# A change to a kernel

A Trainium2 kernel in raw Bass for eight cores. Each change is traced through the code before it is run; then its result is given, and at the end why.

## The inputs

From the reference program:

~~~python
kernel_name = 'mk_seq_preln_d1_jaxref_1024_644334'
def setup_inputs(seed: int = 0):
    np.random.seed(seed)
    _w = jnp.asarray
    def _L0_attn_setup():
        import jax, jax.numpy as jnp
        import numpy as np
        B, S, D = (4, 4096, 1024)
        key = jax.random.key(seed)
        ks = jax.random.split(key, 7)
        scale = 1.0 / np.sqrt(D)
        return {'x': jax.random.normal(ks[0], (B, S, D), dtype=jnp.float32), 'Wk': jax.random.normal(ks[1], (D, D), dtype=jnp.float32) * scale, 'bk': jax.random.normal(ks[2], (D,), dtype=jnp.float32) * scale, 'Wv': jax.random.normal(ks[3], (D, D), dtype=jnp.float32) * scale, 'bv': jax.random.normal(ks[4], (D,), dtype=jnp.float32) * scale, 'Wq': jax.random.normal(ks[5], (D, D), dtype=jnp.float32) * scale, 'bq': jax.random.normal(ks[6], (D,), dtype=jnp.float32) * scale}
    _L0_attn_in = _L0_attn_setup()
    def _L0_ffn_setup():
        import jax, jax.numpy as jnp
        import numpy as np
        MODEL_DIM = 1024
        HIDDEN = 2048
        NUM_GROUPS = 2
        EXPERTS_PER_GP = 4
        NUM_EXPERTS = NUM_GROUPS * EXPERTS_PER_GP
        TOP_K = 2
        B, T = (2, 2048)
        def _swiglu(x):
            a, b = jnp.split(x, 2, axis=-1)
            return jax.nn.silu(a) * b
        key = jax.random.key(seed)
        ks = jax.random.split(key, 7)
        s = 0.02
        return {'x': jax.random.normal(ks[0], (B, T, MODEL_DIM), jnp.float32), 'w_in': jax.random.normal(ks[1], (HIDDEN * 2, MODEL_DIM), jnp.float32) * s, 'w_out': jax.random.normal(ks[2], (MODEL_DIM, HIDDEN), jnp.float32) * s, 'w1': jax.random.normal(ks[3], (HIDDEN * 2, MODEL_DIM), jnp.float32) * s, 'w2': jax.random.normal(ks[4], (NUM_EXPERTS, MODEL_DIM, HIDDEN), jnp.float32) * s, 'wg': jax.random.normal(ks[5], (NUM_GROUPS, MODEL_DIM), jnp.float32) * s, 'we': jax.random.normal(ks[6], (NUM_EXPERTS, MODEL_DIM), jnp.float32) * s, 'gb': jnp.zeros((NUM_GROUPS,), jnp.float32), 'eb': jnp.zeros((NUM_EXPERTS,), jnp.float32)}
    _L0_ffn_in = _L0_ffn_setup()
    _d = {
        "L0_attn_x": _L0_attn_in["x"],
        "L0_attn_Wk": _L0_attn_in["Wk"],
        "L0_attn_bk": _L0_attn_in["bk"],
        "L0_attn_Wv": _L0_attn_in["Wv"],
        "L0_attn_bv": _L0_attn_in["bv"],
        "L0_attn_Wq": _L0_attn_in["Wq"],
        "L0_attn_bq": _L0_attn_in["bq"],
        "L0_ffn_w_in": _L0_ffn_in["w_in"],
        "L0_ffn_w_out": _L0_ffn_in["w_out"],
        "L0_ffn_w1": _L0_ffn_in["w1"],
        "L0_ffn_w2": _L0_ffn_in["w2"],
        "L0_ffn_wg": _L0_ffn_in["wg"],
        "L0_ffn_we": _L0_ffn_in["we"],
        "L0_ffn_gb": _L0_ffn_in["gb"],
        "L0_ffn_eb": _L0_ffn_in["eb"],
    }
    _x0 = _d["L0_attn_x"]
    _d["L0_attn_x"] = jax.random.normal(jax.random.fold_in(jax.random.key(seed), 1), (4, 8192, 1024), dtype=_x0.dtype)
    del _x0
    return _d
~~~

## The kernel

This version passes the check below. Parts that the changes do not touch are left out, as marked.

~~~python
import math
from collections import deque
from contextlib import ExitStack
import numpy as np
import ml_dtypes
import concourse.bass as bass
import concourse.mybir as mybir
from concourse.bass_utils import run_bass_kernel_spmd
F32 = mybir.dt.float32
BF16 = mybir.dt.bfloat16
I32 = mybir.dt.int32
ALU = mybir.AluOpType
ACTF = mybir.ActivationFunctionType
AX = mybir.AxisListType
BF = ml_dtypes.bfloat16
D = 1024
HID = 2048
NE = 8
NCORES = 8
BIG = 1e30
SB0 = 16640
C0 = 1.0 / 32.0
CLASSES = ((0, 1), (0, 2), (0, 3), (1, 3), (1, 2), (2, 3),
           (4, 5), (4, 6), (4, 7), (5, 7), (5, 6), (6, 7))
def _chunkmaj(a, p=128):
    R, C = a.shape
    return np.ascontiguousarray(
        a.reshape(R // p, p, C).transpose(1, 0, 2).reshape(p, (R // p) * C)
    )
def _make_consts():
    N = D
    j = np.arange(512, dtype=np.float64)
    f = np.concatenate([np.arange(0, 512, 2), np.arange(1, 512, 2)]).astype(np.float64)
    ang = 2.0 * np.pi * np.outer(j, f) / N
    cosm = np.cos(ang)
    sinm = np.sin(ang)
    alt = np.where(np.arange(N) % 2 == 0, 1.0, -1.0)
    ft = np.zeros((512, N), dtype=np.float64)
    ft[:, 0:256] = cosm[:, 0:256]
    ft[:, 256:512] = -sinm[:, 0:256]
    ft[:, 256] = alt[0:512]
    ft[:, 512:768] = cosm[:, 256:512]
    ft[:, 768:1024] = -sinm[:, 256:512]
    n_ = np.arange(512, dtype=np.float64)
    angn = 2.0 * np.pi * np.outer(f, n_) / N
    g = np.zeros((N, 512), dtype=np.float64)
    c = 1.0 / (N * math.sqrt(D))
    g[0, :] = c
    g[1:512, :] = math.sqrt(2.0) * np.cos(angn[1:512, :]) * c
    g[512, :] = alt[0:512] * c
    g[513:1024, :] = -math.sqrt(2.0) * np.sin(angn[1:512, :]) * c
    return {
        "ft": _chunkmaj(ft.astype(np.float32).astype(BF)),
        "gmat": _chunkmaj(g.astype(np.float32).astype(BF)),
        "ident": np.eye(128, dtype=np.float32),
        "ltri": np.triu(np.ones((128, 128), dtype=np.float32)),
    }
def _pieces_16(w):
    a = w.reshape(16, 128, 8, 128)
    return np.ascontiguousarray(a.transpose(0, 3, 2, 1).reshape(16, 128, 1024))
def build_nc(T=4096, TP=4096):
    assert T == 4096 and TP == 4096
    NT = T // 128
    NPT = TP // 128
    nc = bass.Bass("TRN2", target_bir_lowering=False)
    x_d = nc.dram_tensor("x", [T, D], F32, kind="ExternalInput")
    xp_d = nc.dram_tensor("xp", [TP, D], F32, kind="ExternalInput")
    mask_d = nc.dram_tensor("mask", [128, 1], F32, kind="ExternalInput")
    wk_d = nc.dram_tensor("Wk", [128, 8 * D], F32, kind="ExternalInput")
    wv_d = nc.dram_tensor("Wv", [128, 8 * D], F32, kind="ExternalInput")
    wq_d = nc.dram_tensor("Wq", [128, 8 * D], F32, kind="ExternalInput")
    bk_d = nc.dram_tensor("bk", [128, 8], F32, kind="ExternalInput")
    bv_d = nc.dram_tensor("bv", [128, 8], F32, kind="ExternalInput")
    bq_d = nc.dram_tensor("bq", [128, 8], F32, kind="ExternalInput")
    ft_d = nc.dram_tensor("ft", [128, 4 * D], BF16, kind="ExternalInput")
    gm_d = nc.dram_tensor("gmat", [128, 8 * 512], BF16, kind="ExternalInput")
    id_d = nc.dram_tensor("ident", [128, 128], F32, kind="ExternalInput")
    lt_d = nc.dram_tensor("ltri", [128, 128], F32, kind="ExternalInput")
    wia_d = nc.dram_tensor("w_inT_a", [16, 128, D], F32, kind="ExternalInput")
    wib_d = nc.dram_tensor("w_inT_b", [16, 128, D], F32, kind="ExternalInput")
    w1a_d = nc.dram_tensor("w1T_a", [16, 128, D], F32, kind="ExternalInput")
    w1b_d = nc.dram_tensor("w1T_b", [16, 128, D], F32, kind="ExternalInput")
    wo_d = nc.dram_tensor("w_outT", [128, 16 * D], F32, kind="ExternalInput")
    w2_d = nc.dram_tensor("w2T", [NE, 128, 16 * D], F32, kind="ExternalInput")
    wg_d = nc.dram_tensor("wgT", [128, 80], F32, kind="ExternalInput")
    gb_d = nc.dram_tensor("gbeb", [128, 10], F32, kind="ExternalInput")
    out_d = nc.dram_tensor("out", [T, D], F32, kind="ExternalOutput")
    x1s_d = nc.dram_tensor("x1s", [T, D], F32)
    hi_d = nc.dram_tensor("hi_s", [T, D], BF16)
    hs_d = nc.dram_tensor("hs_s", [NT, 128, 16, 128], BF16)
    y0_d = nc.dram_tensor("y0_s", [T, D], F32)
    rec_d = nc.dram_tensor("rec_s", [T, 16], F32)
    PE, DVE, ACT, SP, PL = nc.tensor, nc.vector, nc.scalar, nc.sync, nc.gpsimd
    with ExitStack() as glob:
        sem = lambda name: glob.enter_context(nc.semaphore(name))
        def at(name, kb, shape, dt):
            return nc.alloc_sbuf_tensor_at(name, shape, dt, offset=SB0 + int(kb * 1024))
        cofs = [204 * 1024]
        def cst(name, shape, dt):
            n = shape[1] * (2 if dt == BF16 else 4)
            o = cofs[0]
            cofs[0] += (n + 31) // 32 * 32
            assert SB0 + cofs[0] <= 229368
            return nc.alloc_sbuf_tensor_at(name, shape, dt, offset=SB0 + o)
        id_b = cst("id_b", [128, 128], BF16)
        lt_b = cst("lt_b", [128, 128], BF16)
        one_b = cst("one_b", [128, 128], BF16)
        e127 = cst("e127", [128, 128], BF16)
        mask_f = cst("mask_f", [128, 1], F32)
        bcol = cst("bcol", [128, 24], F32)
        bsd = cst("bsd", [128, 24], F32)
        wsum = cst("wsum", [128, 24], F32)
        vsd = cst("vsd", [128, 24], F32)
        m2c = cst("m2c", [128, 4], F32)
        negc = cst("negc", [128, 1], F32)
        posc = cst("posc", [128, 1], F32)
        eps_c = cst("eps_c", [128, 1], F32)
        wg_b = cst("wg_b", [128, 80], BF16)
        gbb = cst("gbb", [128, 10], F32)
        stats = cst("stats", [128, 12], F32)
        aggr = cst("aggr", [128, 8], F32)
        rcol = cst("rcol", [128, 8], F32)
        nrm = cst("nrm", [128, 4], F32)
        qsc = cst("qsc", [128, 4], F32)
        st2 = cst("st2", [128, 12], F32)
        ag2 = cst("ag2", [128, 4], F32)
        rc2 = cst("rc2", [128, 4], F32)
        fl = cst("fl", [128, 8], I32)
        code = cst("code", [128, 4 * NT], I32)
        pos_i = cst("pos_i", [128, NT], I32)
        tok_i = cst("tok_i", [128, NT], I32)
        P = [glob.enter_context(nc.psum_tensor(f"P{i}", [128, D], F32)) for i in range(4)]
        hiT = at("hiT", 0, [128, 8 * T], BF16)
        hiT3 = hiT.ap().rearrange("p (dc n) -> p dc n", dc=8)
        s_cst = sem("s_cst")
        s_ini = sem("s_ini")
        CST = 128
        DVE.memset(one_b[:, :], 1.0)
        DVE.memset(eps_c[:, :], 1e-5)
        DVE.memset(negc[:, :], -C0)
        DVE.memset(posc[:, :], C0)
        DVE.drain()
        DVE.engine_nop().then_inc(s_ini, 1)
        ACT.wait_ge(s_ini, 1)
        PE.wait_ge(s_ini, 1)
        s_ft = sem("s_ft")
        s_gm = sem("s_gm")
        s_w = [sem(f"s_w{i}") for i in range(3)]
        sv_ge = sem("sv_ge")
        sc_w = sem("sc_w")
        sv_w = sem("sv_w")
        st_mt = sem("st_mt")
        sv_mt = sem("sv_mt")
        st_o = sem("st_o")
        sc_cc = sem("sc_cc")
        sx = [sem(f"sx{i}") for i in range(6)]
        cnt_sp = {0: 0, 1: 0, 2: 0, 3: 0}
        ld_need = {}
        ss = [sem(f"ss{i}") for i in range(2)]
        st_f = sem("st_f")
        sc_f = sem("sc_f")
        sv_td = sem("sv_td")
        sv_st = sem("sv_st")
        sc_ln = sem("sc_ln")
        sv_ln = sem("sv_ln")
        st_xT = sem("st_xT")
        sc_xT = sem("sc_xT")
        st_k = sem("st_k")
        st_v = sem("st_v")
        st_q = sem("st_q")
        sc_k = sem("sc_k")
        sc_v = sem("sc_v")
        sc_cq = sem("sc_cq")
        sv_kv = sem("sv_kv")
        sv_cr = sem("sv_cr")
        st_m = sem("st_m")
        sc_m = sem("sc_m")
        sv_m = sem("sv_m")
        st_cm = sem("st_cm")
        sv_q1 = sem("sv_q1")
        sc_nm = sem("sc_nm")
        sv_sc = sem("sv_sc")
        sc_ap = sem("sc_ap")
        st_qT = sem("st_qT")
        sc_qT = sem("sc_qT")
        st_id = sem("st_id")
        sv_x1 = sem("sv_x1")
        sv_l2 = sem("sv_l2")
        sc_l2 = sem("sc_l2")
        sv_hi = sem("sv_hi")
        st_hT = sem("st_hT")
        sc_hT = sem("sc_hT")
        s_hst = [sem(f"s_hst{i}") for i in range(2)]
        with ExitStack() as stA:
            wtk_b = at("wtk_b", 64, [128, 8 * D], BF16)
            wtv_b = at("wtv_b", 80, [128, 8 * D], BF16)
            wtq_b = at("wtq_b", 96, [128, 8 * D], BF16)
            ps_tr, ps_kv, ps_q, ps_id = P
            psA16 = ps_tr[:, 0:512].bitcast(BF16)
            psB16 = ps_tr[:, 512:1024].bitcast(BF16)
            xf = at("xf", 144, [128, 4 * D], F32)
            xln_b = at("xln_b", 160, [128, 2 * D], BF16)
            xT_b = at("xT_b", 164, [128, 2 * D], BF16)
            cqs_b = at("cqs_b", 142, [128, D], BF16)
            with ExitStack() as stF:
                ftb = at("ftb", 112, [128, 4 * D], BF16)
                wch = at("wch", 120, [128, 6 * D], F32)
                wc_b = [at(f"wc{i}_b", 160 + 16 * i, [128, 8 * D], BF16) for i in range(2)]
                m_sb = at("m_sb", 176, [128, 8 * D], BF16)
                hh = at("hh", 168, [128, 2 * 4 * 512], BF16)
                junk = at("junk", 192, [128, 2 * D], BF16)
                zero_b = at("zero_b", 200, [128, 512], BF16)
# ... lines 213 to 218 left out
                def wsrc(p, k):
                    return wch[:, (p % 3 * 2 + k) * D:(p % 3 * 2 + k + 1) * D]
                def w_load(p):
                    if p >= 3:
                        PL.wait_ge(sv_w, p - 2)
                    w, jp = divmod(p, 4)
                    for k in range(2):
                        c = jp + 4 * k
                        PL.dma_start(wsrc(p, k), w_ds[w].ap()[:, c * D:(c + 1) * D]
                                     ).then_inc(s_w[p % 3], 16)
                def w_sum(p):
                    ACT.wait_ge(s_w[p % 3], 32 * (p // 3 + 1))
                    for k in range(2):
                        ai = ACT.activation(junk[:, k * D:(k + 1) * D], wsrc(p, k), ACTF.Identity, scale=-1.0 / D,
                                            accum_out=wsum[:, 2 * p + k:2 * p + k + 1])
                    ACT.drain()
                    ACT.nop().then_inc(sc_w, 1)
# ... lines 236 to 273 left out
                def fold_evac(g, ps):
                    w, dc = divmod(g, 8)
                    ACT.wait_ge(st_f, g + 1)
                    dst = wts[w][:, dc * D:(dc + 1) * D].rearrange("p (r e k) -> p e r k", r=2, e=2)
                    src = ps.ap().rearrange("p (e r k) -> p e r k", r=2, e=2)
                    ACT.activation(dst, src, ACTF.Identity,
                                   scale=math.sqrt(2.0) if w == 0 else 1.0).then_inc(sc_f, 1)
# ... lines 281 to 295 left out
                GTOT = NPT + NT
# ... lines 297 to 300 left out
                def xsrc(g):
                    return xf[:, (g % 4) * D:(g % 4 + 1) * D]
                def sp_load(g):
                    if g >= 4:
                        SP.wait_ge(*(done[g - 4] if g - 4 < NPT else (sv_td, g - 3 - NPT)))
                    ap = xp_t[g] if g < NPT else x_t[g - NPT]
                    s = sx[g % 4]
                    cnt_sp[g % 4] += 16
                    ld_need[g] = (s, cnt_sp[g % 4])
                    SP.dma_start(xsrc(g), ap).then_inc(s, 16)
                def d_stats(g):
                    DVE.wait_ge(*ld_need[g])
                    if g >= 4 and done[g - 4][0] is sc_ap:
                        DVE.wait_ge(*done[g - 4])
                    DVE.bn_stats(stats[:, 0:6], xsrc(g)[:, 0:512])
                    DVE.bn_stats(stats[:, 6:12], xsrc(g)[:, 512:1024])
                    DVE.drain()
                    DVE.bn_aggr(aggr[:, 2 * (g % 4):2 * (g % 4) + 2], stats[:, :])
                    DVE.drain()
                    DVE.engine_nop().then_inc(sv_st, 1)
# ... lines 321 to 377 left out
                BANK = [P[i // 2][:, (i % 2) * 512:(i % 2 + 1) * 512] for i in range(8)]
                STREAM = ((0, 0, 512, 0, 0), (0, 512, 1024, 1, 0), (1, 128, 640, 2, 0),
# ... lines 380 to 382 left out
                REST = ((5, 640, 1024, 7, 0), (7, 896, 1024, 7, 384))
# ... lines 384 to 395 left out
                def gram_evac(eng, part):
                    r, a, b, k, o = part
                    f = ACT.copy if eng is ACT else DVE.tensor_copy
                    return f(m_sb[:, r * D + a:r * D + b], BANK[k][:, o:o + b - a])
                def gram_tr(r, k):
                    b = BANK[k].bitcast(BF16)
                    for q in range(r + 1, 8):
                        mi = PE.transpose(b[:, (q - r - 1) * 128:(q - r) * 128],
                                          m_sb[:, r * D + q * 128:r * D + (q + 1) * 128], id_b[:, :])
                    mi.then_inc(st_mt, 1)
                    DVE.wait_ge(st_mt, r + 1)
                    DVE.tensor_copy(
                        m_sb.ap().rearrange("p (q n) -> p q n", q=8)[:, r + 1:8, r * 128:(r + 1) * 128],
                        b[:, 0:(7 - r) * 128].rearrange("p (q n) -> p q n", n=128)).then_inc(sv_mt, 1)
# ... lines 410 to 421 left out
                def a_evacX(t):
                    ACT.wait_ge(st_xT, t + 1)
                    if t >= 2:
                        ACT.wait_ge(st_v, 2 * (t - 1))
                    ACT.copy(xT_b[:, (t % 2) * D:(t % 2 + 1) * D], ps_kv[:, :]).then_inc(sc_xT, 1)
                def _pj(ps, xt, wt, dc, h):
                    return PE.matmul(ps[:, 512 * h:512 * (h + 1)],
                                     xt[:, dc * 128:(dc + 1) * 128],
                                     wt[:, dc * D + 512 * h: dc * D + 512 * (h + 1)],
                                     start=(dc == 0), stop=(dc == 7))
                def p_projK(t):
                    PE.wait_ge(sc_xT, t + 1)
                    xt = xT_b[:, (t % 2) * D:(t % 2 + 1) * D]
                    for dc in range(8):
                        for h in range(2):
                            mi = _pj(ps_kv, xt, wtk_b, dc, h)
                    mi.then_inc(st_k, 1)
                def p_projQ(t, h):
                    if t >= 1 and h == 0:
                        PE.wait_ge(sc_cq, t)
                    xt = xT_b[:, (t % 2) * D:(t % 2 + 1) * D]
                    for dc in range(8):
                        mi = _pj(ps_q, xt, wtq_b, dc, h)
                    if h == 1:
                        mi.then_inc(st_q, 1)
                def a_evacK(t):
                    ACT.wait_ge(st_k, t + 1)
                    if t >= 1:
                        ACT.wait_ge(sv_kv, t)
                    ACT.copy(kvs_b[:, 0:D], ps_kv[:, :]).then_inc(sc_k, 1)
                def p_projV(t):
# ... lines 453 to 456 left out
                    elif t >= 2:
                        PE.wait_ge(sv_x1, t - 1)
                    xt = xT_b[:, (t % 2) * D:(t % 2 + 1) * D]
                    for h in range(2):
# ... lines 461 to 463 left out
                def a_evacV(t, h):
                    ACT.wait_ge(st_v, 2 * t + h + 1)
                    ACT.copy(kvs_b[:, D + 512 * h:D + 512 * (h + 1)],
                             ps_id[:, 512 * h:512 * (h + 1)]).then_inc(sc_v, 1)
# ... lines 468 to 488 left out
                def d_products(t):
                    DVE.wait_ge(sc_v, 2 * t + 1)
                    if t >= 2:
                        DVE.wait_ge(st_cm, t - 1)
                    cmul(kv_b[:, (t % 2) * D:(t % 2 + 1) * D],
                         kvs_b[:, 0:D], kvs_b[:, D:2 * D], (sc_v, 2 * t + 2))
                    DVE.engine_nop().then_inc(sv_kv, 1)
# ... lines 496 to 511 left out
                def a_evacC(t):
                    ACT.wait_ge(st_cm, t + 1)
                    if t >= 1:
                        ACT.wait_ge(sv_q1, t)
                    ACT.copy(cqs_b[:, 0:D], ps_tr[:, :]).then_inc(sc_cc, 1)
                def a_evacQ(t):
                    ACT.wait_ge(st_q, t + 1)
                    if t >= 1:
                        ACT.wait_ge(sv_q1, t)
                    ACT.copy(cq2_b[:, :], ps_q[:, :]).then_inc(sc_cq, 1)
                def d_queried(t):
                    DVE.wait_ge(sc_cc, t + 1)
                    DVE.wait_ge(sc_cq, t + 1)
                    if t >= 1:
                        DVE.wait_ge(sc_nm, t)
                        DVE.wait_ge(st_qT, t)
                    cmul(qd_b[:, :], cqs_b[:, 0:D], cq2_b[:, :], conj=True)
                    DVE.engine_nop().then_inc(sv_q1, 1)
                def a_norm(t):
                    ACT.wait_ge(sv_q1, t + 1)
                    if t >= 1:
                        ACT.wait_ge(sv_sc, t)
                    ACT.activation(sq_f[:, :], qd_b[:, :], ACTF.Square, accum_out=nrm[:, 0:1])
                def a_norm2(t):
                    ACT.drain()
                    ACT.activation(nrm[:, 1:2], nrm[:, 0:1], ACTF.Ln)
                    ACT.drain()
                    ACT.activation(nrm[:, 2:3], nrm[:, 1:2], ACTF.Exp, scale=0.5)
                    ACT.drain()
                    ACT.nop().then_inc(sc_nm, 1)
                def d_qsc(t):
                    r = 2 * (t % 2)
                    DVE.wait_ge(sc_nm, t + 1)
                    DVE.tensor_scalar(nrm[:, 3:4], nrm[:, 2:3], 1e-9, None, ALU.add)
                    DVE.drain()
                    DVE.reciprocal(qsc[:, r:r + 1], nrm[:, 3:4])
                    DVE.drain()
                    DVE.tensor_scalar(qsc[:, r + 1:r + 2], qsc[:, r:r + 1], -1.0, None, ALU.mult)
                    DVE.drain()
                    DVE.engine_nop().then_inc(sv_sc, 1)
                def p_trQ(t):
                    PE.wait_ge(sv_q1, t + 1)
                    PE.wait_ge(sc_cq, t + 1)
                    for cc in range(8):
                        mi = PE.transpose(psA16[:, cc * 128:(cc + 1) * 128],
                                          qd_b[:, cc * 128:(cc + 1) * 128], id_b[:, :])
                    mi.then_inc(st_qT, 1)
                def a_evacQn(t):
                    ACT.wait_ge(st_qT, t + 1)
                    if t >= 1:
                        ACT.wait_ge(st_id, t)
                    ACT.copy(qT_b[:, :], psA16).then_inc(sc_qT, 1)
                def p_idft(t):
# ... lines 565 to 569 left out
                    else:
                        PE.wait_ge(sv_x1, t)
                    for h in range(2):
                        for i, fc in enumerate((0, 1, 4, 5)):
# ... lines 574 to 579 left out
                def d_x1(t):
# ... lines 581 to 598 left out
                    DVE.drain()
                    DVE.engine_nop().then_inc(sv_x1, 1)
                    DVE.engine_nop().then_inc(sv_td, 1)
                SP.wait_ge(s_w[0], 32)
# ... lines 603 to 605 left out
                def ln_step():
                    pt = ntile[0]
                    ntile[0] += 1
                    sp_load(pt + 3)
                    if pt in on_act:
                        a_lnapply(pt)
                    else:
                        d_apply(pt)
                    d_stats(pt + 2)
                    if pt + 1 not in on_act:
                        a_lnexp(pt + 1)
                def fold_w(w):
                    for g in range(8 * w, 8 * w + 8):
                        if g >= 4:
                            PE.wait_ge(sc_f, g - 3)
                        fold(g, P[g % 4])
                def evac2(i):
                    for g in (2 * i, 2 * i + 1):
                        fold_evac(g, P[g % 4])
# ... lines 625 to 695 left out
                def osum(dc):
                    PE.wait_ge(sv_m, dc + 1)
                    q = (dc % 2) * 2048
                    for j in range(4):
                        mi = PE.matmul(acc_ps[j], one_b[:, :], hh[:, q + j * 512:q + (j + 1) * 512],
                                       start=(dc == 0), stop=(dc == 7))
                    mi.then_inc(st_o, 1)
# ... lines 703 to 732 left out
            def d_st2(t):
                r = t % 2
                x1 = x1_sb[:, r * D:(r + 1) * D]
                DVE.bn_stats(st2[:, 0:6], x1[:, 0:512])
                DVE.bn_stats(st2[:, 6:12], x1[:, 512:1024])
                DVE.drain()
                DVE.bn_aggr(ag2[:, 2 * r:2 * r + 2], st2[:, :])
                DVE.drain()
                DVE.engine_nop().then_inc(sv_l2, 1)
            def a_ln2(t):
                r = t % 2
                ACT.wait_ge(sv_l2, t + 1)
                if t >= 2:
                    ACT.wait_ge(sv_hi, t - 1)
                ACT.activation(rc2[:, 2 * r + 1:2 * r + 2], ag2[:, 2 * r + 1:2 * r + 2],
                               ACTF.Ln, bias=eps_c[:, 0:1])
                ACT.drain()
                ACT.activation(rc2[:, 2 * r:2 * r + 1], rc2[:, 2 * r + 1:2 * r + 2],
                               ACTF.Exp, scale=-0.5)
                ACT.drain()
                ACT.nop().then_inc(sc_l2, 1)
            def d_hi(t):
                r = t % 2
                DVE.wait_ge(sc_l2, t + 1)
                if t >= 2:
                    DVE.wait_ge(s_hst[r], 16 * (t // 2))
                    DVE.wait_ge(st_hT, t - 1)
                DVE.tensor_scalar(hi_b[r][:, :], x1_sb[:, r * D:(r + 1) * D],
                                  ag2[:, 2 * r:2 * r + 1], rc2[:, 2 * r:2 * r + 1],
                                  ALU.subtract, ALU.mult)
                DVE.drain()
                DVE.engine_nop().then_inc(sv_hi, 1)
            def p_trH(t, bank=psB16):
                PE.wait_ge(sv_hi, t + 1)
                PE.wait_ge(sc_cq, min(t + 2, NT))
                r = t % 2
                for cc in range(8):
                    mi = PE.transpose(bank[:, cc * 128:(cc + 1) * 128],
                                      hi_b[r][:, cc * 128:(cc + 1) * 128],
                                      id_b[:, :])
                mi.then_inc(st_hT, 1)
            def a_evacH(t, bank=psB16):
                ACT.wait_ge(st_hT, t + 1)
                ACT.copy(hiT3[:, :, t * 128:(t + 1) * 128],
                         bank.rearrange("p (dc n) -> p dc n", dc=8)).then_inc(sc_hT, 1)
            def sp_hi(t):
                r = t % 2
                SP.wait_ge(sv_hi, t + 1)
                SP.dma_start(hi_t[t], hi_b[r][:, :]).then_inc(s_hst[r], 16)
            def sp_x1(t):
                SP.wait_ge(sv_x1, t + 1)
                SP.dma_start(x1s_t[t, :, :], x1_sb[:, (t % 2) * D:(t % 2 + 1) * D]
                             ).then_inc(ss[t % 2], 16)
            p_trX(0)
            a_evacX(0)
            p_projK(0)
            a_evacK(0)
            p_projQ(0, 0)
            p_projQ(0, 1)
            p_projV(0)
            a_evacV(0, 0)
            a_evacV(0, 1)
            d_products(0)
            for t in range(NT - 1):
                g = NPT + t
                if g + 3 < GTOT:
                    sp_load(g + 3)
                p_cum(t)
                a_evacC(t)
                p_trX(t + 1)
                a_evacX(t + 1)
                if t >= 1:
                    p_idft(t - 1)
                a_evacQ(t)
                p_projK(t + 1)
                p_projV(t + 1)
                p_projQ(t + 1, 0)
                if g + 2 < GTOT:
                    d_stats(g + 2)
                    a_lnapply(g + 2)
                if t >= 1:
                    d_qsc(t - 1)
                    d_x1(t - 1)
                    d_st2(t - 1)
                    sp_x1(t - 1)
                d_queried(t)
                a_evacK(t + 1)
                if t >= 1:
                    a_ln2(t - 1)
                    d_hi(t - 1)
                    sp_hi(t - 1)
                a_evacV(t + 1, 0)
                a_evacV(t + 1, 1)
                a_norm(t)
                if t >= 1:
                    p_trH(t - 1)
                    a_evacH(t - 1)
                p_trQ(t)
                a_evacQn(t)
                a_norm2(t)
                p_projQ(t + 1, 1)
                d_products(t + 1)
        s_wi = [sem(f"s_wi{i}") for i in range(4)]
        s_wo = sem("s_wo")
        st_s1 = sem("st_s1")
        sc_sil = sem("sc_sil")
        sv_g1 = sem("sv_g1")
        st_y = sem("st_y")
        sv_y = sem("sv_y")
        s_xl = [sem(f"s_xl{i}") for i in range(4)]
        s_yo = [sem(f"s_yo{i}") for i in range(4)]
        st_rt = sem("st_rt")
        sv_rt = sem("sv_rt")
        sc_rt = sem("sc_rt")
        sp_io = sem("sp_io")
        s_rec = sem("s_rec")
        s_rs = sem("s_rs")
        s_ga = [sem(f"s_ga{i}") for i in range(3)]
        st_sT = sem("st_sT")
        sc_sT = sem("sc_sT")
        s_hso = [sem(f"s_hso{i}") for i in range(2)]
        s_hg = [sem(f"s_hg{i}") for i in range(8)]
        s_hs = [sem(f"s_hs{i}") for i in range(4)]
        s_we = [sem(f"s_we{e}") for e in range(NE)]
        sv_t = sem("sv_t")
        s_emp = [sem(f"s_emp{j}") for j in range(4)]
        s_ful = [sem(f"s_ful{j}") for j in range(4)]
        s_fre = [sem(f"s_fre{j}") for j in range(4)]
        s_sc = [sem(f"s_sc{i}") for i in range(4)]
        s_ag = [sem(f"s_ag{i}") for i in range(4)]
        gT = at("gT", 64, [128, 16 * 2048], BF16)
        wo_b = at("wo_b", 128, [128, 16 * D], BF16)
        x1r = at("x1r", 160, [128, 4 * D], F32)
        gat = at("gat", 176, [128, 3 * D], BF16)
        recs = at("recs", 182, [128, NT * 16], F32)
        wir = at("wir", 184, [128, 4 * 2 * D], BF16)
        WS = (4 * D, 6 * D, 0, 2 * D)
        sil = at("sil", 200, [128, 4 * 512], BF16)
        hst = [at(f"hst{i}", 64 + 16 * i, [128, NT * 256], BF16) for i in range(2)]
        wR = at("wR", 0, [128, 160 * 512], BF16)
        hsr = at("hsr", 64, [128, 4 * 2048], BF16)
        acc = at("acc", 160, [128, 4 * D], F32)
        SLOT = [128 * 512, 96 * 512, 0, 32 * 512]
        rofs = [160 * 1024, 176 * 1024]
        def rtile(name, n, dt=F32, late=0):
            o = rofs[late]
            rofs[late] += (n * (2 if dt == BF16 else 4) + 31) // 32 * 32
            assert rofs[late] <= (176, 182)[late] * 1024
            return nc.alloc_sbuf_tensor_at(name, [128, n], dt, offset=SB0 + o)
        def b3(t, k):
            return t.ap().rearrange("p (t k) -> p t k", k=k)
        def bc(ap, k):
            return ap.broadcast_to((128, NT, k))
        gl = b3(rtile("gl", NT * 10), 10)
        gd = rtile("gd", NT * 2)
        ge = rtile("ge", NT * 2)
        sel1 = b3(rtile("sel1", NT), 1)
        gmx = b3(rtile("gmx", NT), 1)
        gsm = b3(rtile("gsm", NT), 1)
        m8 = b3(rtile("m8", NT), 1)
        es = b3(rtile("es", NT), 1)
        c1 = b3(rtile("c1", NT), 1)
        pen = b3(rtile("pen", NT * 2), 2)
        outm = b3(rtile("outm", NT * 2), 2)
        msk_t = rtile("msk", NT * 8)
        eex_t = rtile("eex", NT * 8)
        p8 = b3(rtile("p8", NT * 8), 8)
        q_t = rtile("q", NT * 8)
        oh1_t = rtile("oh1", NT * 8)
        oh2_t = rtile("oh2", NT * 8)
        msk, eex, q8, oh1, oh2 = [b3(t, 8) for t in (msk_t, eex_t, q_t, oh1_t, oh2_t)]
        rec = b3(rtile("rec", NT * 16, late=1), 16)
        cls = rtile("cls", 12 * NT, BF16)
        tot = rtile("tot", 12 * NT)
        scn = rtile("scn", 12 * NT)
        posf = b3(rtile("posf", NT), 1)
        ind = rtile("ind", NT * 8, BF16, late=1)
        need = rtile("need", NT * 8, late=1)
        tmp = rtile("tmp", NT * 8, late=1)
        iotas = []
        tcol = rtile("tcol", 256, late=1)
        ones = rtile("ones", 12 * NT)
        desc = b3(rtile("desc", 8), 8)
        fe = rtile("fe", 8, late=1)
        bnd = PL.alloc_register("bnd")
        PL.reg_mov(bnd, T - 1)
        rq = deque()
        cnt = {"v": 0, "c": 0, "t": 0}
        def dv(f, hand=False):
            def run():
                i = f()
                DVE.drain()
                if hand:
                    DVE.engine_nop().then_inc(sv_rt, 1)
            rq.append(run)
            if hand:
                cnt["v"] += 1
            return cnt["v"]
        def build_routing():
            TT, TS, STT = DVE.tensor_tensor, DVE.tensor_scalar, DVE.scalar_tensor_tensor
            RX = AX.X
            def iota(pat, base, mult, n, dst):
                k = len(iotas)
                src = rtile(f"ii{k}", n, I32)
                iotas.append((pat, base, mult, n, src[:, :]))
                dv(lambda: DVE.tensor_copy(dst, src[:, :]))
            rec_f = rec.rearrange("p t k -> p (t k)")
            rq.append(lambda: DVE.wait_ge(st_hT, NT))
            for r in range(2):
                rq.append(lambda r=r: DVE.wait_ge(s_hst[r], 16 * (NT // 2)))
            rq.append(lambda: DVE.wait_ge(sp_io, 3))
            dv(lambda: DVE.memset(rec_f, 0.0))
            dv(lambda: DVE.memset(ones[:, :], 1.0))
            iota([[128, NT]], 0, 1, NT, rec[:, :, 0])
            iota([[1, NT], [0, 8]], 1, 0, 256, tcol[:, :])
            iota([[-1, 8]], 8, 0, 8, desc[:, 0, :])
            def first():
                DVE.wait_ge(st_rt, 1)
                return TT(gl, P[2][:, 0:320].rearrange("p (t k) -> p t k", k=10),
                          gbb.ap().rearrange("p (o k) -> p o k", o=1).broadcast_to((128, NT, 10)),
                          ALU.add)
            dv(first)
            dv(lambda: TT(sel1, gl[:, :, 1:2], gl[:, :, 0:1], ALU.is_gt))
            dv(lambda: TT(gmx, gl[:, :, 1:2], gl[:, :, 0:1], ALU.max))
            dv(lambda: TT(b3(gd, 2), gl[:, :, 0:2], bc(gmx, 2), ALU.subtract))
            dv(lambda: TS(pen[:, :, 0:1], sel1, -BIG, None, ALU.mult))
            dv(lambda: TS(pen[:, :, 1:2], sel1, 1.0, BIG, ALU.subtract, ALU.mult))
            dv(lambda: DVE.tensor_copy(outm[:, :, 0:1], sel1))
            dv(lambda: TS(outm[:, :, 1:2], sel1, -1.0, 1.0, ALU.mult, ALU.add))
            for g in range(2):
                dv(lambda g=g: TT(msk[:, :, 4 * g:4 * g + 4], gl[:, :, 2 + 4 * g:6 + 4 * g],
                                  bc(pen[:, :, g:g + 1], 4), ALU.add))
            dv(lambda: DVE.reduce_max(m8[:, :, 0], msk, axis=RX))
            h1 = dv(lambda: TT(msk, msk, bc(m8, 8), ALU.subtract), hand=True)
            def exps():
                ACT.wait_ge(sv_rt, h1)
                ACT.activation(ge[:, :], gd[:, :], ACTF.Exp)
                ACT.activation(eex_t[:, :], msk_t[:, :], ACTF.Exp)
                ACT.drain()
                ACT.nop().then_inc(sc_rt, 1)
                DVE.wait_ge(sc_rt, 1)
            rq.append(exps)
            ge3 = b3(ge, 2)
            dv(lambda: TT(gsm, ge3[:, :, 0:1], ge3[:, :, 1:2], ALU.add))
            dv(lambda: DVE.reduce_sum(es[:, :, 0], eex, axis=RX))
# ... lines 978 to 997 left out
            def prefix():
                PE.wait_ge(sv_rt, hp)
                PE.matmul(P[2][:, 512:896], lt_b[:, :], cls[:, :], start=True, stop=True)
                PE.matmul(P[3][:, 0:384], one_b[:, :], cls[:, :], start=True, stop=True
                          ).then_inc(st_rt, 1)
                DVE.wait_ge(st_rt, 2)
# ... lines 1004 to 1012 left out
            def scatter():
                PL.wait_ge(sv_rt, hs_)
                for t in range(NT):
                    PL.indirect_dma_start(
                        rec_d[:, :], bass.IndirectOffsetOnAxis(ap=pos_i[:, t:t + 1], axis=0),
                        rec[:, t, :], None, bounds_check=bnd, oob_is_err=True
                    ).then_inc(s_rec, 16)
                SP.wait_ge(s_rec, 16 * NT)
                SP.dma_start(b3(recs, 16), rec_d.ap().rearrange("(t p) k -> p t k", p=128)
                             ).then_inc(s_rs, 16)
# ... lines 1023 to 1029 left out
            def totals():
                PE.wait_ge(sv_rt, hn)
                PE.wait_ge(sv_y, 16)
                PE.matmul(P[3][:, 512:768], one_b[:, :], ind[:, :], start=True, stop=True
                          ).then_inc(st_rt, 1)
                DVE.wait_ge(st_rt, 3)
# ... lines 1036 to 1039 left out
            dv(lambda: STT(code3, need3[:, :, 4:8], 2.0, need3[:, :, 0:4], ALU.mult, ALU.add))
            dv(lambda: TT(tmp[:, :], need[:, :], tcol[:, :], ALU.mult))
            dv(lambda: DVE.tensor_reduce(fe[:, 0:8], tmp.ap().rearrange("p (t e) -> p e t", e=8),
                                         axis=RX, op=ALU.max))
            cnt["fin"] = dv(lambda: DVE.tensor_copy(fl[:, :], fe[:, :]), hand=True)
        def pump(n):
            for _ in range(n):
                if rq and rq[0] is not None:
                    rq.popleft()()
        build_routing()
        RFIN, RTOK, RPOS = cnt["fin"], cnt["tok"], cnt["pos"]
        def s1_end(gi):
            return 4 * (gi + 1) if gi < 32 else 128 + 8 * (gi - 31)
        def w_load(gi):
            s = gi % 4
            if gi >= 4:
                PL.wait_ge(st_s1, s1_end(gi - 4))
            hc = gi % 16
            pa, pb = (wia_d, wib_d) if gi < 32 else (w1a_d, w1b_d)
            PL.dma_start(wir[:, WS[s]: WS[s] + D], pa.ap()[hc]).then_inc(s_wi[s], 16)
            PL.dma_start(wir[:, WS[s] + D: WS[s] + 2 * D], pb.ap()[hc]).then_inc(s_wi[s], 16)
        def ab_banks(k):
            return [b[:, (k % 2) * 512:(k % 2 + 1) * 512] for b in (P[1:3] if k < 4 else P[0:2])]
        def ab_pe(gi, k, rhs, first):
            s = gi % 4
            pa, pb = ab_banks(k)
            if first:
                PE.wait_ge(s_wi[s], 32 * (gi // 4 + 1))
            if k >= 2:
                PE.wait_ge(sv_g1, k - 1)
            for dc in range(8):
                PE.matmul(pa, wir[:, WS[s] + dc * 128: WS[s] + (dc + 1) * 128], rhs(dc),
                          start=(dc == 0), stop=(dc == 7))
            for dc in range(8):
                mi = PE.matmul(pb, wir[:, WS[s] + D + dc * 128: WS[s] + D + (dc + 1) * 128],
                               rhs(dc), start=(dc == 0), stop=(dc == 7))
            mi.then_inc(st_s1, 1)
        def ab_act(k):
            sl = sil[:, (k % 4) * 512:(k % 4 + 1) * 512]
            ACT.wait_ge(st_s1, k + 1)
            ACT.activation(sl, ab_banks(k)[0], ACTF.Silu).then_inc(sc_sil, 1)
        def ab_dve(k, dst):
            DVE.wait_ge(sc_sil, k + 1)
            dst(sil[:, (k % 4) * 512:(k % 4 + 1) * 512], ab_banks(k)[1]).then_inc(sv_g1, 1)
        def ab_step(gi, k, rhs, dst, first):
            ab_pe(gi, k, rhs, first)
            ab_act(k)
            ab_dve(k, dst)
        def s_rhs(k):
            o = k // 64 * 2048 + k % 4 * 512
            return lambda dc: hiT[:, dc * T + o: dc * T + o + 512]
        def s_dst(k):
            go = k // 4 % 16 * 2048 + k % 4 * 512
            return lambda sl, pb: DVE.tensor_mul(gT[:, go:go + 512], sl, pb)
        def gates():
            PE.wait_ge(s_cst, CST)
            for t in range(NT):
                for dc in range(8):
                    mi = PE.matmul(P[2][:, 10 * t:10 * t + 10],
                                   hiT[:, dc * T + t * 128: dc * T + (t + 1) * 128],
                                   wg_b[:, dc * 10:(dc + 1) * 10],
                                   start=(dc == 0), stop=(dc == 7))
            mi.then_inc(st_rt, 1)
        x1t_d = x1s_d.ap().rearrange("(n p) d -> n p d", p=128)
        y0_t = y0_d.ap().rearrange("(n p) d -> n p d", p=128)
        def x1_load(m):
            s = m % 4
            if m >= 4:
                SP.wait_ge(s_yo[s], 16 * (m // 4))
            SP.dma_start(x1r[:, s * D:(s + 1) * D], x1t_d[m]).then_inc(s_xl[s], 16)
        def y_tile(m):
            ps = P[2 + m % 2]
            s = m % 4
            i = m % 16
            if m == 0:
                PE.wait_ge(s_wo, 32)
                PE.wait_ge(sv_rt, RPOS)
            if i == 0:
                PE.wait_ge(sv_g1, 64 * (m // 16 + 1))
            if m >= 2:
                PE.wait_ge(sv_y, m - 1)
            for hc in range(16):
                for h in range(2):
                    mi = PE.matmul(ps[:, 512 * h:512 * (h + 1)],
                                   gT[:, hc * 2048 + i * 128: hc * 2048 + (i + 1) * 128],
                                   wo_b[:, hc * D + 512 * h: hc * D + 512 * (h + 1)],
                                   start=(hc == 0), stop=(hc == 15))
            mi.then_inc(st_y, 1)
            DVE.wait_ge(st_y, m + 1)
            DVE.wait_ge(s_xl[s], 16 * (m // 4 + 1))
            DVE.tensor_add(x1r[:, s * D:(s + 1) * D], x1r[:, s * D:(s + 1) * D], ps[:, :]
                           ).then_inc(sv_y, 1)
            SP.wait_ge(sv_y, m + 1)
            SP.dma_start(y0_t[m], x1r[:, s * D:(s + 1) * D]).then_inc(s_yo[s], 16)
        def gather(t):
            s = t % 3
            if t >= 3:
                PL.wait_ge(st_sT, t - 2)
            PL.indirect_dma_start(
                gat[:, s * D:(s + 1) * D], None, hi_d[:, :],
                bass.IndirectOffsetOnAxis(ap=tok_i[:, t:t + 1], axis=0),
                bounds_check=bnd, oob_is_err=True).then_inc(s_ga[s], 16)
        def sorted_tr(t):
            s = t % 3
            b = P[t % 4 // 2][:, (t % 2) * 512:(t % 2 + 1) * 512].bitcast(BF16)
            PE.wait_ge(s_ga[s], 16 * (t // 3 + 1))
            if t == 0:
                PE.wait_ge(sv_g1, 128)
            if t >= 4:
                PE.wait_ge(sc_sT, t - 3)
            for cc in range(8):
                mi = PE.transpose(b[:, cc * 128:(cc + 1) * 128],
                                  gat[:, s * D + cc * 128: s * D + (cc + 1) * 128], id_b[:, :])
            mi.then_inc(st_sT, 1)
            ACT.wait_ge(st_sT, t + 1)
            ACT.copy(hiT3[:, :, t * 128:(t + 1) * 128],
                     b.rearrange("p (dc n) -> p dc n", dc=8)).then_inc(sc_sT, 1)
        PL.wait_ge(sv_cr, 1)
        for gi in range(2):
            w_load(gi)
        PL.wait_ge(sv_hi, NT)
        PL.wait_ge(st_id, NT)
        for pat, base, mult, n, dst in iotas:
            PL.iota(dst, pat, base=base, channel_multiplier=mult).then_inc(sp_io, 1)
        for r in range(2):
            PL.wait_ge(ss[r], 16 * (NT // 2))
            PL.wait_ge(s_hst[r], 16 * (NT // 2))
        w_load(2)
        for h2 in range(2):
            PL.dma_start(wo_b[:, h2 * 8 * D:(h2 + 1) * 8 * D],
                         wo_d.ap()[:, h2 * 8 * D:(h2 + 1) * 8 * D]).then_inc(s_wo, 16)
        z = NT - 1
        p_cum(z)
        a_evacC(z)
        p_idft(z - 1)
        a_evacQ(z)
        PE.wait_ge(sc_k, NT)
        PE.wait_ge(sc_cq, NT)
        PE.wait_ge(sc_hT, z - 1)
        ab_pe(0, 0, s_rhs(0), True)
        ab_pe(0, 1, s_rhs(1), False)
        d_qsc(z - 1)
        d_x1(z - 1)
        d_st2(z - 1)
        sp_x1(z - 1)
        ab_act(0)
        a_ln2(z - 1)
        ab_dve(0, s_dst(0))
        d_queried(z)
        d_hi(z - 1)
        sp_hi(z - 1)
        ab_act(1)
        a_norm(z)
        ab_dve(1, s_dst(1))
        ab_pe(0, 2, s_rhs(2), False)
        p_trH(z - 1)
        a_evacH(z - 1)
        p_trQ(z)
        a_evacQn(z)
        a_norm2(z)
        ab_act(2)
        d_qsc(z)
        ab_dve(2, s_dst(2))
        ab_pe(0, 3, s_rhs(3), False)
        p_idft(z)
        ab_act(3)
        ab_dve(3, s_dst(3))
        d_x1(z)
        d_st2(z)
        a_ln2(z)
        d_hi(z)
        sp_x1(z)
        sp_hi(z)
        PE.wait_ge(sc_qT, NT)
        PE.wait_ge(sc_hT, z)
        for c in range(2):
            for hc in range(16):
                gi = c * 16 + hc
                w_load(gi + 3)
                for nb in range(4):
                    k = gi * 4 + nb
                    if gi == 16 and nb == 0:
                        DVE.wait_ge(st_y, 16)
                    if gi >= 1:
                        ab_step(gi, k, s_rhs(k), s_dst(k), nb == 0)
                    if gi >= 2:
                        pump(2)
                if gi == 1:
                    PE.wait_ge(sv_g1, 4)
                    p_trH(NT - 1, P[2][:, 0:512].bitcast(BF16))
                    a_evacH(NT - 1, P[2][:, 0:512].bitcast(BF16))
                    PE.wait_ge(sc_hT, NT)
                    gates()
            pump(1000)
            if c == 0:
                rq.popleft()
                SP.wait_ge(sv_rt, RPOS)
                for m in range(3):
                    x1_load(m)
            else:
                PL.wait_ge(sv_rt, RTOK)
                for t in range(3):
                    gather(t)
            for i in range(16):
                m = c * 16 + i
                if m + 3 < NT:
                    x1_load(m + 3)
                y_tile(m)
                if c == 1:
                    for t in (2 * i, 2 * i + 1):
                        sorted_tr(t)
                        if t + 3 < NT:
                            gather(t + 3)
        def e_load(e):
            o = SLOT[e % 4]
            for h2 in range(2):
                PL.dma_start(wR[:, o + h2 * 8 * D: o + (h2 + 1) * 8 * D],
                             w2_d.ap()[e, :, h2 * 8 * D:(h2 + 1) * 8 * D]).then_inc(s_we[e], 16)
        def hs_load(t):
            s = t % 4
            if t >= 4:
                SP.wait_ge(sv_t, t - 3)
            if t % 4 == 0:
                SP.wait_ge(s_hg[t // 4], 16)
            SP.dma_start(hsr[:, s * 2048:(s + 1) * 2048],
                         hs_d.ap()[t].rearrange("p h n -> p (h n)")).then_inc(s_hs[s], 16)
        def acc_load(t):
            s = t % 4
            if t >= 4:
                PL.wait_ge(s_sc[s], 16 * (t // 4))
            PL.indirect_dma_start(
                acc[:, s * D:(s + 1) * D], None, y0_d[:, :],
                bass.IndirectOffsetOnAxis(ap=tok_i[:, t:t + 1], axis=0),
                bounds_check=bnd, oob_is_err=True).then_inc(s_ag[s], 16)
        PE.wait_ge(sc_sT, NT)
        for hc in range(16):
            gi = 32 + hc
            if gi + 3 < 48:
                w_load(gi + 3)
            if hc == 0:
                PL.wait_ge(st_y, NT)
                e_load(0)
                e_load(1)
            pr = hc // 2
            h3 = hst[pr % 2].ap().rearrange("p (t h n) -> p t h n", t=NT, h=2)
            for nb in range(8):
                k = 128 + hc * 8 + nb
                if hc == 0 and nb == 0:
                    DVE.wait_ge(st_y, NT)
                if hc % 2 == 0 and nb == 0 and pr >= 2:
                    DVE.wait_ge(s_hso[pr % 2], 16 * (pr // 2))
                r4 = lambda ap: ap.rearrange("p (t n) -> p t n", n=128)
                ab_step(gi, k, lambda dc: hiT[:, dc * T + nb * 512: dc * T + (nb + 1) * 512],
                        lambda sl, pb: DVE.tensor_mul(h3[:, nb * 4:nb * 4 + 4, hc % 2, :],
                                                      r4(sl), r4(pb)), nb == 0)
                if hc == 15:
                    SP.wait_ge(sv_g1, k + 1)
                    SP.dma_start(
                        hs_d.ap()[4 * nb:4 * nb + 4, :, 14:16, :].rearrange("t p h n -> p t (h n)"),
                        hst[1].ap().rearrange("p (t n) -> p t n", t=NT)[:, 4 * nb:4 * nb + 4, :]
                    ).then_inc(s_hg[nb], 16)
                    if nb == 4:
                        SP.wait_ge(s_hso[0], 64)
                        SP.wait_ge(s_hso[1], 48)
                        for t in range(3):
                            hs_load(t)
            if hc == 12:
                for s in range(4):
                    PL.wait_ge(s_yo[s], 16 * (NT // 4))
                for t in range(3):
                    acc_load(t)
            if hc % 2 == 1 and hc < 15:
                SP.wait_ge(sv_g1, 128 + 8 * (hc + 1))
                SP.dma_start(hs_d.ap()[:, :, hc - 1:hc + 1, :].rearrange("t p h n -> p t (h n)"),
                             hst[pr % 2].ap().rearrange("p (t n) -> p t n", t=NT)
                             ).then_inc(s_hso[pr % 2], 16)
        PL.wait_ge(st_s1, 256)
        e_load(2)
        e_load(3)
        for eng in (PE, DVE, PL):
            eng.wait_ge(sv_rt, RFIN)
        code_pe = [PE.alloc_register(f"code_pe{j}") for j in range(4)]
        code_dve = [DVE.alloc_register(f"code_dve{j}") for j in range(4)]
        last = [PL.alloc_register(f"last{j}") for j in range(4)]
        PL.reg_load(last, fl[0:1, 0:4])
        last_dve = [DVE.alloc_register(f"last_dve{j}") for j in range(4)]
        DVE.reg_load(last_dve, fl[0:1, 0:4])
        for j in range(4):
            DVE.engine_nop().then_inc(s_emp[j], 1)
        for j in range(4):
            with PL.If_eq(last[j], 0):
                PL.wait_ge(s_we[j], 32)
                e_load(4 + j)
            PL.end_ifs()
        def pe_visit(t, e):
            s, j = t % 4, e % 4
            PE.wait_ge(s_we[e], 32)
            PE.wait_ge(s_hs[s], 16 * (t // 4 + 1))
            PE.wait_ge(s_emp[j], 1)
            PE.nop().then_inc(s_emp[j], -1)
            for hc in range(16):
                for h in range(2):
                    mi = PE.matmul(P[j][:, 512 * h:512 * (h + 1)],
                                   hsr[:, s * 2048 + hc * 128: s * 2048 + (hc + 1) * 128],
                                   wR[:, SLOT[j] + hc * D + 512 * h: SLOT[j] + hc * D + 512 * (h + 1)],
                                   start=(hc == 0), stop=(hc == 15))
            mi.then_inc(s_ful[j], 1)
        def dve_visit(t, e):
            s, j = t % 4, e % 4
            DVE.wait_ge(s_ful[j], 1)
            DVE.engine_nop().then_inc(s_ful[j], -1)
            DVE.wait_ge(s_ag[s], 16 * (t // 4 + 1))
            a = acc[:, s * D:(s + 1) * D]
            DVE.scalar_tensor_tensor(a, P[j][:, :], recs[:, t * 16 + 1 + e: t * 16 + 2 + e], a,
                                     ALU.mult, ALU.add)
            DVE.drain()
            DVE.engine_nop().then_inc(s_emp[j], 1)
            if e < 4:
                with DVE.If_eq(last_dve[j], t + 1):
                    DVE.engine_nop().then_inc(s_fre[j], 1)
                DVE.end_ifs()
        def visits(eng, one, codes, t):
            eng.reg_load(codes, code[0:1, 4 * t:4 * t + 4])
            for j in range(4):
                with eng.If_ne(codes[j], 0):
                    with eng.If_ne(codes[j], 2):
                        one(t, j)
                    with eng.If_ne(codes[j], 1):
                        one(t, j + 4)
                    eng.end_ifs()
                eng.end_ifs()
        PE.wait_ge(sv_y, NT)
        PE.wait_ge(sv_g1, 256)
        for t in range(NT):
            if t + 3 < NT:
                hs_load(t + 3)
            visits(PE, pe_visit, code_pe, t)
            visits(DVE, dve_visit, code_dve, t)
# ... lines 1378 to 1391 left out
        for s in range(4):
            SP.wait_ge(s_sc[s], 16 * (NT // 4))
        for e in range(NE):
            SP.wait_ge(s_we[e], 32)
    return nc
def kernel(L0_attn_x, L0_attn_Wk, L0_attn_bk, L0_attn_Wv, L0_attn_bv,
# ... lines 1398 to 1400 left out
    T = S // 2
    xf = np.ascontiguousarray(np.asarray(L0_attn_x, dtype=np.float32)).reshape(Bsz * S, D)
    consts = _make_consts()
    def colmaj(v):
        return np.ascontiguousarray(np.asarray(v, dtype=np.float32).reshape(8, 128).T)
# ... lines 1406 to 1412 left out
    shared_w = {
# ... lines 1414 to 1422 left out
        "w2T": np.ascontiguousarray(np.stack(
            [_chunkmaj(np.ascontiguousarray(w2[e].T)) for e in range(NE)])),
        "wgT": _chunkmaj(np.ascontiguousarray(wgT)),
        "gbeb": np.ascontiguousarray(np.broadcast_to(np.concatenate(
# ... lines 1427 to 1448 left out
~~~

## The check

Each version is built for the chip and then run in the instruction-level simulator with its race detector on. The run must end, and the outputs must be finite and agree with the reference within bounds. A version can fail by a data race, a semaphore race, a deadlock, NaN or inf, wrong values, a read of memory that it has not written, or a refusal by the build. The simulator fills memory that was never written with NaN and refuses most reads of bytes that still belong to an earlier tile.

## Change 1, to the kernel above

~~~diff
--- before.py
+++ after.py
@@ -89,6 +89,7 @@
     hi_d = nc.dram_tensor("hi_s", [T, D], BF16)
     hs_d = nc.dram_tensor("hs_s", [NT, 128, 16, 128], BF16)
     y0_d = nc.dram_tensor("y0_s", [T, D], F32)
+    w2b_d = nc.dram_tensor("w2_s", [NE, 128, 16 * D], BF16)
     rec_d = nc.dram_tensor("rec_s", [T, 16], F32)
     PE, DVE, ACT, SP, PL = nc.tensor, nc.vector, nc.scalar, nc.sync, nc.gpsimd
     with ExitStack() as glob:
@@ -854,6 +855,7 @@
         s_hg = [sem(f"s_hg{i}") for i in range(8)]
         s_hs = [sem(f"s_hs{i}") for i in range(4)]
         s_we = [sem(f"s_we{e}") for e in range(NE)]
+        s_c2 = sem("s_c2")
         sv_t = sem("sv_t")
         s_emp = [sem(f"s_emp{j}") for j in range(4)]
         s_ful = [sem(f"s_ful{j}") for j in range(4)]
@@ -1157,6 +1159,15 @@
         PL.wait_ge(sv_cr, 1)
         for gi in range(2):
             w_load(gi)
+        for e in range(NE):
+            for h2 in range(2):
+                n = 2 * e + h2
+                if n >= 2:
+                    PL.wait_ge(sv_x1, 2 * n - 3)
+                    PL.wait_ge(s_c2, 16 * (n - 1))
+                PL.dma_start(w2b_d.ap()[e, :, h2 * 8 * D:(h2 + 1) * 8 * D],
+                             w2_d.ap()[e, :, h2 * 8 * D:(h2 + 1) * 8 * D]).then_inc(s_c2, 16)
+        PL.wait_ge(s_c2, 16 * 2 * NE)
         PL.wait_ge(sv_hi, NT)
         PL.wait_ge(st_id, NT)
         for pat, base, mult, n, dst in iotas:
@@ -1254,7 +1265,7 @@
             o = SLOT[e % 4]
             for h2 in range(2):
                 PL.dma_start(wR[:, o + h2 * 8 * D: o + (h2 + 1) * 8 * D],
-                             w2_d.ap()[e, :, h2 * 8 * D:(h2 + 1) * 8 * D]).then_inc(s_we[e], 16)
+                             w2b_d.ap()[e, :, h2 * 8 * D:(h2 + 1) * 8 * D]).then_inc(s_we[e], 16)
         def hs_load(t):
             s = t % 4
             if t >= 4:
~~~

### Trace

1. The diff, in order.
 - Hunk 1 adds the internal DRAM tensor `w2b_d`, `[NE, 128, 16 * D]`, BF16.
 - Hunk 2 adds one semaphore, `s_c2`.
 - Hunk 3 adds, on `PL`, sixteen DRAM-to-DRAM DMAs from `w2_d` (F32) to `w2b_d` (BF16). They are paced by `sv_x1` and `s_c2` and followed by a wait for `16 * 2 * NE`.
 - Hunk 4 makes `e_load` read `w2b_d` instead of `w2_d`. Its slots in `wR` and its `s_we[e]` increments stay as they are.

2. Space and names. `w2b_d` lies in DRAM, so no SBUF offset or PSUM bank moves. Its size is 8 * 128 * 16384 * 2 = 33,554,432 bytes. The printed semaphores number under the 256 on the core, of which some are reserved, and `s_c2` does not occur elsewhere in the printed lines. Its highest value is 256, which equals the highest waited value on `st_s1` and `sv_g1` (256), so the magnitude is already in use.

3. Legality of the cast. The source is F32 and the destination BF16, issued from `PL`. The Trainium skill's DMA page ties a casting DMA to the GpSimd software path, and that is the engine used. Each piece covers 128 rows of 8 * 1024 = 8192 contiguous elements, 32 KiB in and 16 KiB out per row. The old `e_load` moved the same row shape with the same cast into SBUF. Both slowest dimensions are 128, and no destination element is named twice.

4. Coverage and layout. For e = 0 the pieces write columns 0:8192 and 8192:16384. The same holds for e = 3 and for e = 7 (n = 14 and 15). Together they cover every element of `w2b_d`. `e_load(e)` reads the same index expression, `[e, :, h2 * 8 * D:(h2 + 1) * 8 * D]`, so no permutation enters. The matmul operand was rounded to BF16 before and is rounded to BF16 now, once in each case. The new `e_load` is BF16 to BF16 and needs no cast.

5. Can `e_load` read `w2b_d` before it is written? `PL.wait_ge(s_c2, 16 * 2 * NE)` asks for 256, and exactly 16 DMAs of 16 increments each exist. The full total means that all have landed. The first `e_load(0)` stands later in the same `PL` stream, after `PL.wait_ge(st_y, NT)`. The conditional `e_load(4 + j)` comes later still. The data dependence is closed by the wait for 256.

6. Does the `sv_x1` pacing deadlock? The waits are n = 2: `sv_x1 >= 1`; n = 3: 3; n = 8: 13; n = 15: 27. `d_x1` increments `sv_x1` once per tile. The loop over t in 0..30 calls `d_x1(t - 1)` for t = 1..30, thus 30 increments before any tail code. The printed loop waits on nothing that `PL` issues after this block. `w_load(0)` and `w_load(1)` precede the block. 27 is therefore reachable.

7. Work behind the block on `PL`. The iotas, `w_load(2)` and the `wo_b` loads now stand behind all sixteen copies. The tail's `ab_pe(0, ...)` uses gi = 0, loaded earlier. DVE's `sp_io` wait for 3 belongs to routing, pumped from gi = 2 on. `PL.wait_ge(sv_hi, NT)` still needs only PE, ACT, DVE and SP. No cycle appears; the effect is delay only.

8. Is each `s_c2` wait inside the loop well defined? The increments in flight, by hand:
 - n = 0 and n = 1 issue without a wait, so two DMAs are outstanding and 32 increments are due.
 - n = 2 waits `s_c2 >= 16`. DMA 0 and DMA 1 both feed this count, and nothing orders DMA 1 behind DMA 0.
 - n = 3 waits for 32 with 48 due. DMA 2 was issued after a count of 16, so DMAs 1 and 2 may both be running, and perhaps DMA 0 too.
 - n = 8 waits for 112 with 128 due.
 - n = 15 waits for 224 with 240 due.
 
 At every one of these fourteen waits the threshold is 16 below what has been issued. The missing 16 may belong to either DMA in flight, or be split over both.

9. Could issue order on the one `PL` queue settle this? The Trainium skill's DMA page says that sixteen engines finish independently. It also says that two DMAs in flight on one semaphore let a later one's increments fill an earlier one's count, and it asks for one semaphore per in-flight slot. A software-path DMA posts from all sixteen engines, so 16 may be reached with some engines having finished both DMAs and others neither. Queue order gives no closure.

10. Could the `sv_x1` wait order DMA n - 2 before the wait? `sv_x1` comes from DVE, and no printed DVE wait names `s_c2` or reads `w2b_d`. It delays the issue and proves nothing about the copies. The last two DMAs before n = 2 remain unordered with the `>= 16` wait on every schedule of the program.

11. Comparison with the other DMA semaphores. `s_we[e]` takes two DMAs and is waited at 32, the sum. `s_rec` takes 32 scatters and is waited at `16 * NT`, the sum. `s_hso[pr % 2]`, `s_yo[s]`, `s_ag[s]` and `s_ga[s]` are split by slot, so each wait covers every DMA issued on that semaphore. `s_c2` is unlike them: its intermediate waits sit below the outstanding total.

12. Does the ambiguity corrupt data? No. The copies write disjoint pieces, and the intermediate waits merely limit how many run. Values would be right if the run ended. The fault concerns the semaphore only, and the check includes a semaphore race even where no byte is wrong.

13. Omitted lines. `d_x1`, `p_cum`, `w_add` and others are partly left out; the `s_c2` finding does not rest on them. `sv_x1` increments are printed.

14. Weighing. Layout, cast, coverage, the final wait and the progress of `PL` all close. What stays open is `PL.wait_ge(s_c2, 16 * (n - 1))`, met first at n = 2, where the increments of DMA 0 and DMA 1 can each satisfy 16. This is present in the structure on every schedule, so the forecast is a semaphore race report at that wait. The remaining doubt is whether the detector treats DMAs of one issuing queue as ordered; in that case the version would pass.

Verdict before the run: it fails with a semaphore race (chance of passing: 20 in 100).

### Result

The version failed with a semaphore race.

~~~text
SemaphoreRace: Pool (I-8746) waits for semaphore $208 s_c2 >= 16, which can be met by Pool (I-8743) (incremented it to 16) and also by Pool (I-8744) (incremented it to 32): on hardware the wait may pass after either.
~~~

## Trying a fix

Step 8 found this fault: `s_c2 >= 16` is the wait at n = 2, and Pool I-8743 and I-8744 are copies n = 0 and n = 1. The repair tried here uses one semaphore per copy in flight, with two kept.

~~~diff
--- before.py
+++ after.py
@@ -856,5 +856,5 @@
         s_hs = [sem(f"s_hs{i}") for i in range(4)]
         s_we = [sem(f"s_we{e}") for e in range(NE)]
-        s_c2 = sem("s_c2")
+        s_c2 = [sem(f"s_c2_{i}") for i in range(2)]
         sv_t = sem("sv_t")
         s_emp = [sem(f"s_emp{j}") for j in range(4)]
@@ -1165,8 +1165,9 @@
                 if n >= 2:
                     PL.wait_ge(sv_x1, 2 * n - 3)
-                    PL.wait_ge(s_c2, 16 * (n - 1))
+                    PL.wait_ge(s_c2[n % 2], 16 * (n // 2))
                 PL.dma_start(w2b_d.ap()[e, :, h2 * 8 * D:(h2 + 1) * 8 * D],
-                             w2_d.ap()[e, :, h2 * 8 * D:(h2 + 1) * 8 * D]).then_inc(s_c2, 16)
-        PL.wait_ge(s_c2, 16 * 2 * NE)
+                             w2_d.ap()[e, :, h2 * 8 * D:(h2 + 1) * 8 * D]).then_inc(s_c2[n % 2], 16)
+        for s in range(2):
+            PL.wait_ge(s_c2[s], 16 * NE)
         PL.wait_ge(sv_hi, NT)
         PL.wait_ge(st_id, NT)
~~~

Before copy n, its semaphore has had n // 2 copies issued, and the wait asks for 16 times that, so every wait names the full total. Each semaphore ends at 16 * 8 = 128, which both final waits require before `e_load` can read `w2b_d`. One more semaphore is needed. A fault hidden behind the first report in the delayed Pool work is the remaining risk, and it looks small. Chance of passing: 90 in 100.

The patched version passed the check.

The run confirms that two semaphores with full-count waits clear the report and that no second fault lay behind it; the patched version was not run on a chip. The patch cures the fault. Two copies may still be in flight, all sixteen remain, and only the freedom to issue copy n before copy n - 2 is complete is given up. No other printed place shows the same slip.

## Why change 1 failed

The rule is that an increment which a wait does not count must be ordered after that wait, or after the increments that it counted. Copy 1's increments were ordered after neither at n = 2. The Trainium skill's DMA page gives the mechanism: engines finish independently, so each in-flight slot needs its own semaphore. Before the change these copies did not exist, and `e_load` read `w2_d` directly.

On a chip the old waits would only throttle inexactly. The pieces are disjoint, and `PL.wait_ge(s_c2, 16 * 2 * NE)` takes all 256 counts before any `e_load` reads `w2b_d`. By the code, only the checker objects.

The trace in hindsight. The forecast was right. Step 8 decided it with the count at n = 2, and step 9 refused to let the queue's issue order close it; both hold. The result settles the doubt in step 14: at this wait the detector does not treat the increments of the two DMAs of one issuing queue as ordered. Step 6 leaned on `d_x1`, which is partly left out, though its `sv_x1` increment is printed; the patched version keeps the same pacing and ends in the simulator. Step 12's claim that the data stay sound follows from the final wait; no run showed the failing version's values.

To carry over. When DMAs are throttled by a shared completion semaphore, compare each wait with the total already issued on it: where two DMAs are in flight together, a threshold that needs the increments of one but not of both is ambiguous. A threshold below the total is safe when the increments left over are ordered after the wait or after those that it counts. A semaphore per in-flight slot, each waited at its full issued count, removes the ambiguity.
